# A change to a kernel

A Trainium2 kernel in raw Bass. Each change is traced through the code before it is run; then its result is given, and at the end why.

## The inputs

From the reference program:

~~~python
kernel_name = 'mk_seq_postln_d1_jaxref_r8_26aad3'
_drawn_inputs = setup_inputs
def setup_inputs(seed: int=0):
    np.random.seed(seed)
    _w = jnp.asarray
    def _L0_attn_setup():
        import jax, jax.numpy as jnp
        import numpy as np
        import math
        NUM_HEADS = 8
        D_HEAD = 128
        DEPTH = 1
        LAMBDA_INIT = 0.8 - 0.6 * math.exp(-0.3 * DEPTH)
        EPS = 1e-05
        key = jax.random.key(seed)
        ks = jax.random.split(key, 10)
        B, N, D = (2, 256, 128)
        s = 0.02
        return {'X': jax.random.normal(ks[0], (B, N, D), jnp.float32), 'Wq': jax.random.normal(ks[1], (2 * D_HEAD * NUM_HEADS, D), jnp.float32) * s, 'Wk': jax.random.normal(ks[2], (2 * D_HEAD * NUM_HEADS, D), jnp.float32) * s, 'Wv': jax.random.normal(ks[3], (2 * D_HEAD * NUM_HEADS, D), jnp.float32) * s, 'Wo': jax.random.normal(ks[4], (D, 2 * D_HEAD * NUM_HEADS), jnp.float32) * s, 'lambda_q1': jax.random.normal(ks[5], (NUM_HEADS, D_HEAD), jnp.float32) * 0.1, 'lambda_k1': jax.random.normal(ks[6], (NUM_HEADS, D_HEAD), jnp.float32) * 0.1, 'lambda_q2': jax.random.normal(ks[7], (NUM_HEADS, D_HEAD), jnp.float32) * 0.1, 'lambda_k2': jax.random.normal(ks[8], (NUM_HEADS, D_HEAD), jnp.float32) * 0.1, 'rms_scale': jnp.ones((2 * D_HEAD,), jnp.float32)}
    _L0_attn_in = _L0_attn_setup()
    def _L0_ffn_setup():
        import jax, jax.numpy as jnp
        import numpy as np
        NUM_EXPERTS = 8
        EXPERT_CAPACITY = 2.0
        key = jax.random.key(seed)
        k1, k2, k3, k4 = jax.random.split(key, 4)
        B, T, C, H, E = (4, 512, 128, 512, NUM_EXPERTS)
        x = jax.random.normal(k1, (B, T, C), jnp.float32)
        gate_w = jax.random.normal(k2, (C, E), jnp.float32) * 0.02
        w1 = jax.random.normal(k3, (E, C, H), jnp.float32) * 0.02
        w2 = jax.random.normal(k4, (E, H, C), jnp.float32) * 0.02
        return {'x': x, 'gate_w': gate_w, 'w1': w1, 'w2': w2}
    _L0_ffn_in = _L0_ffn_setup()
    _d = {'L0_attn_X': _L0_attn_in['X'], 'L0_attn_Wq': _L0_attn_in['Wq'], 'L0_attn_Wk': _L0_attn_in['Wk'], 'L0_attn_Wv': _L0_attn_in['Wv'], 'L0_attn_Wo': _L0_attn_in['Wo'], 'L0_attn_lambda_q1': _L0_attn_in['lambda_q1'], 'L0_attn_lambda_k1': _L0_attn_in['lambda_k1'], 'L0_attn_lambda_q2': _L0_attn_in['lambda_q2'], 'L0_attn_lambda_k2': _L0_attn_in['lambda_k2'], 'L0_attn_rms_scale': _L0_attn_in['rms_scale'], 'L0_ffn_gate_w': _L0_ffn_in['gate_w'], 'L0_ffn_w1': _L0_ffn_in['w1'], 'L0_ffn_w2': _L0_ffn_in['w2']}
    _x0 = _d['L0_attn_X']
    _d['L0_attn_X'] = jax.random.normal(jax.random.fold_in(jax.random.key(seed), 1), (2, 1024, 128), dtype=_x0.dtype)
    del _x0
    return _d
def setup_inputs(seed=0):
    import zlib
    import numpy as np
    out = dict(_drawn_inputs(seed))
    spreads = {'L0_attn_rms_scale': (1.0, 0.2)}
    factors = {'L0_attn_lambda_k2': 3.025, 'L0_ffn_gate_w': 5.373, 'L0_ffn_w1': 4.805, 'L0_ffn_w2': 4.739}
    for name, (base, spread) in spreads.items():
        noise = np.random.default_rng([zlib.crc32(name.encode()), seed]).standard_normal(out[name].shape)
        drawn = base * np.exp(spread * noise) if base else spread * noise
        out[name] = jnp.asarray(drawn.astype(out[name].dtype))
    for name, factor in factors.items():
        out[name] = (out[name] * factor).astype(out[name].dtype)
    return out
~~~

## The kernel

This version passes the check below. Parts that the changes do not touch are left out, as marked.

~~~python
import concourse.bass as bass
from concourse import mybir
from contextlib import ExitStack
import math
F32 = mybir.dt.float32
F32R = mybir.dt.float32r
I32 = mybir.dt.int32
ALU = mybir.AluOpType
ACT = mybir.ActivationFunctionType
AX = mybir.AxisListType
def need(eng, sem, value):
    if isinstance(value, int) and value <= 0:
        return
    eng.wait_ge(sem, value)
def build(nc, X, Wq, Wk, Wv, Wo, lq1, lk1, lq2, lk2, rms_scale, gate_w, w1, w2, out):
    B, N, D = X.shape
    H, DH = lq1.shape
    DV = 2 * DH
    E = gate_w.shape[1]
    F = w1.shape[2]
    P = 128
    QT = N // P
    KT = N // P
    TPH = B * QT
    GT = 4
    GPH = TPH // GT
    NC = 512
    NCH = N // NC
    CAP = int(2.0 * N / E)
    LAMBDA_INIT = 0.8 - 0.6 * math.exp(-0.3)
    SCALE = 1.0 / math.sqrt(DH)
# ... lines 32 to 37 stand in the diff
    LEVELS = 30 // LB
    LAG_T = 1
    LAG_U = 6
    LAG_O = 10
    LAG_Y = 11
# ... lines 43 to 45 left out
    with ctx:
        def sb(name, shape, dt=F32):
            return ctx.enter_context(nc.sbuf_tensor(name, shape, dt))
        def ps(name, shape, dt=F32):
            return ctx.enter_context(nc.psum_tensor(name, shape, dt))
        def sem(name):
            return ctx.enter_context(nc.semaphore(name))
        xres = sb("xres", [P, TPH, D])
        xk_hi = sb("xk_hi", [P, TPH, D], F32R)
        xk_lo = sb("xk_lo", [P, TPH, D], F32R)
        xt_hi = sb("xt_hi", [P, B * N], F32R)
        xt_lo = sb("xt_lo", [P, B * N], F32R)
        q_hi = sb("q_hi", [P, B, 2, N], F32R)
        q_lo = sb("q_lo", [P, B, 2, N], F32R)
        prob = sb("prob", [P, 2, 2, N])
        attn = sb("attn", [P, 2, N])
        at32 = sb("at32", [P, 2, N])
        at_hi = sb("at_hi", [P, 2, KT, NC], F32R)
        at_lo = sb("at_lo", [P, 2, KT, NC], F32R)
        u_hi = sb("u_hi", [P, NC], F32R)
        u_lo = sb("u_lo", [P, NC], F32R)
# ... lines 67 to 75 left out
        ww_hi = sb("ww_hi", [P, WWN], F32R)
        ww_lo = sb("ww_lo", [P, WWN], F32R)
        rms_c = sb("rms_c", [P, 2])
        rms_raw = sb("rms_raw", [P, 2])
        ident = sb("ident", [P, P])
# ... lines 81 to 89 left out
        psum1 = sb("psum1", [P, TPH])
# ... lines 91 to 93 left out
        osq = sb("osq", [P, 2, DV])
        ssq = sb("ssq", [P, 2])
        es1 = sb("es1", [P, 2])
        s1sq = sb("s1sq", [P, TPH])
        eps_c = sb("eps_c", [P, 1])
# ... lines 99 to 119 stand in the diff
        pr = sb("pr", [P, QT, R])
        pst = sb("pst", [P, 3, TPH])
        p_rows = weights[0:R, 0:N]
        rows = weights[:, N:2 * N]
        tie, cum = prob[:, 1, 0, :], prob[:, 1, 1, :]
        sel = sb("sel", [R, P])
        grp = sb("grp", [P, P])
        base = sb("base", [P, 1], I32)
        cand = sb("cand", [P, 1], I32)
        jcur = sb("jcur", [P, 1], I32)
        step = sb("step", [P, 1], I32)
        pw = sb("pw", [P, 1])
        cnt = sb("cnt", [P, 1])
        hit = sb("hit", [P, 1])
# ... lines 134 to 139 stand in the diff
        o_ps = ps("o_ps", [P, NC])
        x_in = [sem(f"x_in{b}") for b in range(B)]
        qk_in, vo_in, lam_in_s, rms_in = sem("qk_in"), sem("vo_in"), sem("lam_in_s"), sem("rms_in")
        const_ready = sem("const_ready")
        xt_ready, xt_hi_done, xt_split = sem("xt_ready"), sem("xt_hi_done"), sem("xt_split")
        xk_hi_done, xk_split = sem("xk_hi_done"), sem("xk_split")
        lam_prod, lam_sum, lam_exp, lam_diag, lam_ps = (
            sem("lam_prod"), sem("lam_sum"), sem("lam_exp"), sem("lam_diag"), sem("lam_ps"))
        lam_ready, lam_head, rms_ready = sem("lam_ready"), sem("lam_head"), sem("rms_ready")
        m_ready, m_hi_done, m_split = sem("m_ready"), sem("m_hi_done"), sem("m_split")
        q_ready, q_hi_done, q_split = sem("q_ready"), sem("q_hi_done"), sem("q_split")
        wt_ready, wt_hi_done, wt_split = sem("wt_ready"), sem("wt_hi_done"), sem("wt_split")
        wp_ready, wp_hi_done, wp_split, ww_installed = (
            sem("wp_ready"), sem("wp_hi_done"), sem("wp_split"), sem("ww_installed"))
        scores_ready, negmax_ready, prob_ready = sem("scores_ready"), sem("negmax_ready"), sem("prob_ready")
        rs2_ready, coef_ready, attn_ready = sem("rs2_ready"), sem("coef_ready"), sem("attn_ready")
        t_ready, t_copied, at_hi_done, at_split = sem("t_ready"), sem("t_copied"), sem("at_hi_done"), sem("at_split")
        u_ready, u_hi_done, u_split = sem("u_ready"), sem("u_hi_done"), sem("u_split")
        s1sq_ready = sem("s1sq_ready")
        o_ready, ssq_ready, es1_ready, var_ready, fac_ready, y_added = (
            sem("o_ready"), sem("ssq_ready"), sem("es1_ready"), sem("var_ready"), sem("fac_ready"), sem("y_added"))
        out_done = sem("out_done")
# ... lines 162 to 183 stand in the diff
        def exists(h, r, first):
            return not (first and r < 0)
        block = ctx.enter_context(nc.Block())
        def heads(eng, slot):
            for i in range(TPH):
                slot(0, i, True, False, False)
            with eng.Fori(1, H - 1) as h:
                for i in range(TPH):
                    slot(h, i, False, False, False)
            for i in range(TPH):
                slot(H - 1, i, False, True, False)
            for i in range(TPH, TPH + LAG_Y):
# ... lines 196 to 205 stand in the diff
                sp.dma_start(xres[:, b * QT:(b + 1) * QT, :],
                             X[b].rearrange("(t p) d -> p t d", p=P)).then_inc(x_in[b], 16)
            wq_v = Wq.rearrange("(h m e) d -> h e m d", m=2, e=P)
# ... lines 209 to 211 left out
            def load_qk(h):
                sp.dma_start(wq_s[:, :, :], wq_v[bass.ds(h, 1)].rearrange("a e m d -> (a e) m d")).then_inc(qk_in, 16)
                sp.dma_start(wk_s[:, :, :], wk_v[bass.ds(h, 1)].rearrange("a e m d -> (a e) m d")).then_inc(qk_in, 16)
# ... lines 215 to 221 left out
            with nc.allow_non_contiguous_dma(reason="256 numbers, once"):
                sp.dma_start(rms_raw[:, :], rms_scale.rearrange("(m e) -> e m", e=P)).then_inc(rms_in, 16)
            with sp.Fori(1, H) as h:
                sp.wait_ge(m_ready, h)
                load_qk(h)
                sp.wait_ge(wp_ready, h)
                load_vo(h)
            sp.dma_start(gate_s[:, :], gate_w).then_inc(gate_in, 16)
            w2_v = w2.rearrange("e (f p) c -> e p f c", p=P)
            def load_w1(e):
                sp.dma_start(w1_raw, w1[bass.ds(e, 1)].rearrange("a c f -> (a c) f")).then_inc(w1_in, 16)
# ... lines 233 to 258 stand in the diff
                             x1[:, b * QT:(b + 1) * QT, :]).then_inc(out_done, 16)
            sp.wait_ge(out_done, 16 * B)
        @block.gpsimd
        def _(pool):
            pool.memset(ident[:, :], 0.0).then_inc(const_ready, 1)
            pool.memset(ones[:, :], 1.0).then_inc(const_ready, 1)
            pool.memset(neg_half[:, :], -0.5).then_inc(const_ready, 1)
            pool.memset(eps_c[:, :], EPS * DV).then_inc(const_ready, 1)
            pool.wait_ge(const_ready, 4)
            pool.affine_select(out=ident[:, :], in_=ident[:, :], compare_op=ALU.not_equal, fill=1.0, base=0,
                               pattern=[[-1, P]], channel_multiplier=1).then_inc(const_ready, 1)
# ... lines 270 to 274 left out
            def slot(h, i, first, last, tail):
                t = TPH * h + i
                r = i - LAG_O
                if exists(h, r, first) and r < TPH:
                    tt, par = t - LAG_O, r % 2
# ... lines 280 to 292 left out
                if exists(h, r, first) and r < TPH:
                    tt, par, g = t - LAG_T, r % 2, (r // GT) % 2
# ... lines 295 to 301 left out
                    src = at32[:, par, :].rearrange("p (k q) -> p k q", q=P)
# ... lines 303 to 316 left out
            pool.memset(grp[:, :], 1.0).then_inc(sel_ready, 1)
            pool.memset(base[:, :], 0).then_inc(sel_ready, 1)
            pool.memset(pw[:, :], float(2 ** (LB * (LEVELS - 1)))).then_inc(sel_ready, 1)
            pool.iota(jcur[:, :], pattern=[[0, 1]], base=0, channel_multiplier=1).then_inc(sel_ready, 1)
            for n, (buf, pat, mult) in enumerate((
                    (sel[:, :], [[1, P]], -REP),
                    (grp[:, :].rearrange("p (g j) -> p g j", j=REP), [[-REP, R], [0, REP]], 1))):
                pool.wait_ge(sel_ready, 5 + 2 * n)
                pool.affine_select(out=buf, in_=buf, compare_op=ALU.is_ge, fill=0.0, base=0, pattern=pat,
                                   channel_multiplier=mult).then_inc(sel_ready, 1)
# ... lines 327 to 348 stand in the diff
        @block.scalar
        def _(act):
            for b in range(B):
                act.wait_ge(xt_ready, b + 1)
                act.activation(xt_hi[:, b * N:(b + 1) * N], ring[b][:, :], ACT.Copy).then_inc(xt_hi_done, 1)
            def q_round(h, which, maps=(0, 1)):
                for m in maps:
                    b = 1 if which == "b" else 0
                    for c in range(NCH):
                        cols = slice(c * NC, (c + 1) * NC)
# ... lines 359 to 363 left out
            def slot(h, i, first, last, tail):
# ... lines 365 to 388 left out
                if exists(h, r, first) and r < TPH:
                    tt = t - LAG_T
# ... lines 391 to 395 left out
                if exists(h, r, first) and r < TPH:
                    tt, par = t - LAG_O, r % 2
                    act.wait_ge(o_ready, tt + 1)
                    need(act, var_ready, tt - 1)
                    need(act, ssq_ready, tt - 1)
                    act.activation(osq[:, par, :], o_ps[:, 0:DV], ACT.Square,
                                   accum_out=ssq[:, par:par + 1]).then_inc(ssq_ready, 1)
            heads(act, slot)
            def ln_squares(n):
                b = n % B
                act.wait_ge(ln_cent, n + 1)
                act.activation(sq[:, b * QT:(b + 1) * QT, :], x1[:, b * QT:(b + 1) * QT, :],
                               ACT.Square).then_inc(ln_sq, 1)
# ... lines 409 to 432 stand in the diff
                act.activation(x1[:, b * QT:(b + 1) * QT, :], ring[b][:, :].rearrange("p (t d) -> p t d", d=D),
                               ACT.Copy).then_inc(back_copied, 1)
            for n in range(B, 2 * B):
                ln_squares(n)
        @block.vector
        def _(dve):
            for b in range(B):
                dve.wait_ge(x_in[b], 16)
                s = slice(b * QT, (b + 1) * QT)
                dve.tensor_copy(xk_hi[:, s, :], xres[:, s, :]).then_inc(xk_hi_done, 1)
# ... lines 443 to 447 left out
            def m_parts(h):
                dve.wait_ge(m_ready, h + 1)
                src = ring[0][:, 0:2 * D].rearrange("p (m d) -> p m d", m=2)
# ... lines 451 to 454 left out
            def q_parts(h, which, maps=(0, 1)):
                for m in maps:
                    b = 1 if which == "b" else 0
                    for c in range(NCH):
                        cols = slice(c * NC, (c + 1) * NC)
# ... lines 460 to 571 left out
            def layer_norm_end(n):
                s = slice((n % B) * QT, (n % B + 1) * QT)
                dve.wait_ge(ln_fac, n + 1)
                dve.scalar_tensor_tensor(out=x1[:, s, :], in0=x1[:, s, :], scalar=math.sqrt(D),
                                         in1=stat[:, 2, s].unsqueeze(2).broadcast_to([P, QT, D]),
                                         op0=ALU.mult, op1=ALU.mult).then_inc(ln_done, 1)
            def norms(n0):
# ... lines 579 to 582 left out
                for n in range(n0, n0 + B):
                    layer_norm_sums(n)
                for n in range(n0, n0 + B):
# ... lines 586 to 603 stand in the diff
                return a.unsqueeze(2).broadcast_to([P, TPH, E])
            dve.wait_ge(gate_ready, 1)
            dve.tensor_reduce(pst[:, 0, :], lg, axis=AX.X, op=ALU.max).then_inc(gate_step, 1)
            dve.wait_ge(gate_step, 1)
            dve.tensor_tensor(pv, lg, over_e(pst[:, 0, :]), ALU.subtract).then_inc(gate_step, 1)
# ... lines 609 to 612 left out
            dve.wait_ge(gate_step, 4)
            dve.tensor_tensor(pv, pv, over_e(pst[:, 2, :]), ALU.mult).then_inc(gate_step, 1)
            dve.wait_ge(prows_ready, 1)
# ... lines 616 to 622 stand in the diff
            with dve.Fori(0, LEVELS) as lv:
                dve.wait_ge(next_ready, 1 + 3 * lv)
                dve.tensor_tensor(cand[:, :], base[:, :], jcur[:, :], ALU.bitwise_or).then_inc(cand_ready, 1)
                dve.wait_ge(cand_ready, lv + 1)
                dve.tensor_scalar(tie, rows, cand[:, :].bitcast(F32), None, ALU.is_ge, ALU.add,
                                  accum_out=cnt[:, :]).then_inc(cnt_ready, 1)
                dve.tensor_scalar(jcur[:, :], jcur[:, :], LB, None,
                                  ALU.logical_shift_right).then_inc(next_ready, 1)
# ... lines 631 to 638 left out
            dve.wait_ge(next_ready, 1 + 3 * LEVELS)
            thr = base[:, :].bitcast(F32)
            dve.tensor_scalar(tie, rows, thr, None, ALU.is_gt, ALU.add, accum_out=cnt_gt[:, :]).then_inc(tie_step, 1)
            dve.wait_ge(tie_step, 1)
            dve.tensor_scalar(free_n[:, :], cnt_gt[:, :], -1.0, float(CAP), ALU.mult, ALU.add).then_inc(tie_step, 1)
            dve.tensor_scalar(tie, rows, thr, None, ALU.is_equal).then_inc(tie_step, 1)
            dve.wait_ge(tie_step, 3)
            dve.tensor_tensor_scan(cum, tie, tie, 0.0, ALU.add, ALU.max).then_inc(tie_step, 1)
            dve.wait_ge(tie_step, 4)
# ... lines 648 to 687 stand in the diff
        def _(pe):
            pe.wait_ge(const_ready, 5)
            for b in range(B):
                pe.wait_ge(x_in[b], 16)
                for j in range(QT):
                    last_t = pe.transpose(ring[b][:, j * P:(j + 1) * P], xres[:, b * QT + j, :], ident[:, :])
                last_t.then_inc(xt_ready, 1)
            def three(dst, a_hi, a_lo, b_hi, b_lo, start=True, stop=True):
                pe.matmul(dst, a_hi, b_hi, start=start, stop=False)
                pe.matmul(dst, a_hi, b_lo, start=False, stop=False)
                return pe.matmul(dst, a_lo, b_hi, start=False, stop=stop)
# ... lines 699 to 704 left out
            def q_product(h, which, maps=(0, 1)):
                b = 1 if which == "b" else 0
                for m in maps:
                    for c in range(NCH):
                        cols = slice(b * N + c * NC, b * N + (c + 1) * NC)
# ... lines 710 to 720 left out
            def slot(h, i, first, last, tail):
                t = TPH * h + i
                if not tail:
                    b, qt = i // QT, i % QT
                    q = slice(qt * P, (qt + 1) * P)
                    for m in range(2):
# ... lines 727 to 737 left out
                        for c in range(NCH):
# ... lines 739 to 742 left out
                            cols = slice(b * N + c * NC, b * N + (c + 1) * NC)
# ... lines 744 to 747 left out
                if exists(h, r, first) and r < TPH:
                    tt = t - LAG_T
                    pe.wait_ge(attn_ready, tt + 1)
                    need(pe, t_copied, tt)
                    for k in range(KT):
                        last_t = pe.transpose(t_ps[:, k * P:(k + 1) * P], attn[:, r % 2, k * P:(k + 1) * P],
# ... lines 754 to 777 left out
                if put_in[2]:
                    for m in range(2):
                        last_w = pe.matmul(ring[0][:, 0:D], wv_s[:, m, :], wot_s[:, m, :],
                                           start=(m == 0), stop=(m == 1))
# ... lines 782 to 787 stand in the diff
                if put_in[0]:
                    q_product(h, "b", (1,))
                if put_in[1]:
                    q_product(h + 1, "a", (1,))
                if put_in[2]:
                    pe.wait_ge(vo_in, 32 * (h + 1))
                    for m in range(2):
                        pe.transpose(ring[1][:, m * P:(m + 1) * P], wv_s[:, m, :], ident[:, :])
                    for m in range(2):
# ... lines 797 to 813 stand in the diff
                for j in range(QT):
                    last_t = pe.transpose(ring[b][:, j * P:(j + 1) * P], x1[:, b * QT + j, :], ident[:, :])
                last_t.then_inc(x1t_ready, 1)
            pe.wait_ge(gate_in, 16)
            pe.wait_ge(x1t_copied, B)
# ... lines 819 to 825 stand in the diff
            for j in range(QT):
                last_p = pe.transpose(t_ps[0:R, j * P:(j + 1) * P], pr[:, j, :], ident[:, :])
            last_p.then_inc(prows_ready, 1)
            pe.wait_ge(prows_copied, 1)
            pe.wait_ge(sel_ready, 9)
            for c in range(NCH):
                last_r = pe.matmul(t_ps[:, c * NC:(c + 1) * NC], sel[:, :], p_rows[:, c * NC:(c + 1) * NC],
                                   start=True, stop=True)
            last_r.then_inc(rows_ready, 1)
# ... lines 835 to 873 stand in the diff
                last_t.then_inc(back_ready, 1)
_INS = ["L0_attn_X", "L0_attn_Wq", "L0_attn_Wk", "L0_attn_Wv", "L0_attn_Wo", "L0_attn_lambda_q1",
# ... lines 876 to 892 left out
~~~

## The check

Each version is built for the chip and then run in the instruction-level simulator with its race detector on. The run must end, and the outputs must be finite and agree with the reference within bounds. A version can fail by a data race, a semaphore race, a deadlock, NaN or inf, wrong values, a read of memory that it has not written, or a refusal by the build. The simulator fills memory that was never written with NaN and refuses most reads of bytes that still belong to an earlier tile.

## Change 1, to the kernel above

~~~diff
--- before.py
+++ after.py
@@ -32,6 +32,9 @@
     EPS = 1e-5
     WWN = DV + D
     FT = F // P
+    CT = CAP // P
+    SL = B * CAP
+    assert CAP % P == 0 and SL == NC
     R = B * E
     REP = P // R
     LB = REP.bit_length() - 1
@@ -99,21 +102,32 @@
         var_o = sb("var_o", [P, 2])
         fac = sb("fac", [P, 2])
         x1 = xres
-        x1t = prob[:, 0].rearrange("p m n -> p (m n)")
-        acc_t = prob[:, 1].rearrange("p m n -> p (m n)")
+        acc_t = prob[:, 0].rearrange("p m n -> p (m n)")
         sq = attn[:, :, :].rearrange("p a n -> p (a n)").rearrange("p (t d) -> p t d", d=D)
-        gelu = attn
+        x1_hi, x1_lo = xk_hi, xk_lo
         w1_raw = at32[:, 0, 0:F]
         w2_raw = at32[:, 0, F:2 * F]
-        prod = at32[:, 1, :]
-        w1_hi = xk_hi[:, 0:FT, :]
-        w1_lo = xk_lo[:, 0:FT, :]
-        w2_hi = xk_hi[:, FT:2 * FT, :]
-        w2_lo = xk_lo[:, FT:2 * FT, :]
-        g_hi = at_hi[:, :, :, :].rearrange("p b (f c) n -> p b f c n", c=NCH)
-        g_lo = at_lo[:, :, :, :].rearrange("p b (f c) n -> p b f c n", c=NCH)
+        w1_hi, w2_hi = (xt_hi[:, n * F:(n + 1) * F].rearrange("p (f c) -> p f c", c=P) for n in range(2))
+        w1_lo, w2_lo = (xt_lo[:, n * F:(n + 1) * F].rearrange("p (f c) -> p f c", c=P) for n in range(2))
+        gat = at_hi[:, 0].rearrange("p k n -> p (k n)").rearrange("p (b t s) -> p b t s", b=B, s=CAP)
+        sca = at_lo[:, 0].rearrange("p k n -> p (k n)").rearrange("p (b s t) -> p b s t", b=B, t=N)
+        xs_hi, xs_lo = u_hi, u_lo
+        gelu = attn[:, :, :].rearrange("p a (c n) -> p (a c) n", n=SL)
+        g_hi = q_hi[:, 0].rearrange("p m (c n) -> p (m c) n", n=SL)
+        g_lo = q_lo[:, 0].rearrange("p m (c n) -> p (m c) n", n=SL)
+        yt = osq[:, :, :].rearrange("p a n -> p (a n)")
+        y_hi = q_hi[:, 1, 0, 0:SL].rearrange("p (s d) -> p s d", d=D)
+        y_lo = q_lo[:, 1, 0, 0:SL].rearrange("p (s d) -> p s d", d=D)
+        prod = at32[:, 1, :].rearrange("p (a n) -> p a n", n=NC)
         weights = sb("weights", [P, B * N])
-        tick = sb("tick", [P, B, FT])
+        slot_of = prob[:, 1].rearrange("p m n -> p (m n)")
+        slot_row = sb("slot_row", [P, CAP])
+        slot_col = sb("slot_col", [P, CT])
+        slot_row_i = sb("slot_row_i", [P, CAP], I32)
+        slot_col_i = sb("slot_col_i", [P, CT], I32)
+        slot_tok = sb("slot_tok", [P, QT, R])
+        slot_e = sb("slot_e", [P, QT, B])
+        tick = sb("tick", [P, B])
         gate_s = sb("gate_s", [D, E])
         stat = sb("stat", [P, 4, TPH])
         ln_eps = sb("ln_eps", [P, TPH])
@@ -134,6 +148,7 @@
         cnt_gt = sb("cnt_gt", [P, 1])
         free_n = sb("free_n", [P, 1])
         w_dram = nc.dram_tensor("w_dram", (R, N), F32).ap()
+        slot_dram = nc.dram_tensor("slot_dram", (R, N), F32).ap()
         ring = [ps("ring_a", [P, N]), ps("ring_b", [P, N])]
         t_ps = ps("t_ps", [P, N])
         u_ps = ps("u_ps", [P, NC])
@@ -162,22 +177,28 @@
         eps_ready, ln_sum, ln_mean, ln_cent, ln_sq, ln_ssq, ln_var, ln_fac, ln_done = (
             sem("eps_ready"), sem("ln_sum"), sem("ln_mean"), sem("ln_cent"), sem("ln_sq"), sem("ln_ssq"),
             sem("ln_var"), sem("ln_fac"), sem("ln_done"))
-        gate_in, x1t_ready, x1t_copied, x1t_hi_done, x1t_split, acc_ready = (
-            sem("gate_in"), sem("x1t_ready"), sem("x1t_copied"), sem("x1t_hi_done"), sem("x1t_split"),
-            sem("acc_ready"))
+        gate_in, x1t_ready, x1t_copied, x1_hi_done, x1_split = (
+            sem("gate_in"), sem("x1t_ready"), sem("x1t_copied"), sem("x1_hi_done"), sem("x1_split"))
         gate_ready, gate_step, gate_exp, prows_ready, prows_copied, rows_ready, rows_copied = (
             sem("gate_ready"), sem("gate_step"), sem("gate_exp"), sem("prows_ready"), sem("prows_copied"),
             sem("rows_ready"), sem("rows_copied"))
         sel_ready, base_ready, cand_ready, cnt_ready, hit_ready, votes_ready, step_ready = (
             sem("sel_ready"), sem("base_ready"), sem("cand_ready"), sem("cnt_ready"), sem("hit_ready"),
             sem("votes_ready"), sem("step_ready"))
-        next_ready, tie_step, w_stored, w_in = (
-            sem("next_ready"), sem("tie_step"), sem("w_stored"), [sem("w_in0"), sem("w_in1")])
+        next_ready, tie_step, w_stored, slots_stored = (
+            sem("next_ready"), sem("tie_step"), sem("w_stored"), sem("slots_stored"))
+        w_in, slots_in = [sem(f"w_in{b}") for b in range(B)], [sem(f"slots_in{b}") for b in range(B)]
+        slot_tok_ready, slot_tok_copied, slot_e_ready, gat_ready, sca_ready = (
+            sem("slot_tok_ready"), sem("slot_tok_copied"), sem("slot_e_ready"), sem("gat_ready"),
+            sem("sca_ready"))
         w1_in, w2_in, w1_hi_done, w1_split, w2_hi_done, w2_split = (
             sem("w1_in"), sem("w2_in"), sem("w1_hi_done"), sem("w1_split"), sem("w2_hi_done"), sem("w2_split"))
-        up_ready, gelu_ready, g_hi_done, g_split, down_ready, prod_ready, acc_added = (
-            sem("up_ready"), sem("gelu_ready"), sem("g_hi_done"), sem("g_split"), sem("down_ready"),
-            sem("prod_ready"), sem("acc_added"))
+        xs_ready, xs_hi_done, xs_lo_done, up_ready, gelu_ready, g_hi_done, g_split = (
+            sem("xs_ready"), sem("xs_hi_done"), sem("xs_lo_done"), sem("up_ready"), sem("gelu_ready"),
+            sem("g_hi_done"), sem("g_split"))
+        down_ready, yt_copied, y_ready, y_hi_done, y_split, out_ready, prod_ready, acc_added = (
+            sem("down_ready"), sem("yt_copied"), sem("y_ready"), sem("y_hi_done"), sem("y_split"),
+            sem("out_ready"), sem("prod_ready"), sem("acc_added"))
         back_ready, back_copied, ticked = sem("back_ready"), sem("back_copied"), sem("ticked")
         def q_index(h, which, m):
             return 4 * h + (2 if which == "b" else 0) + m
@@ -196,10 +217,13 @@
                 slot(H - 1, i, False, True, True)
         def experts(eng, step_of):
             step_of(0, True, False)
-            with eng.Fori(1, E - 1) as e:
+            step_of(1, False, False)
+            with eng.Fori(2, E - 1) as e:
                 step_of(e, False, False)
             step_of(E - 1, False, False)
             step_of(E, False, True)
+        def is_at(e, n):
+            return isinstance(e, int) and e == n
         @block.sync
         def _(sp):
             for b in range(B):
@@ -233,26 +257,35 @@
             def load_w2(e):
                 sp.dma_start(w2_raw.rearrange("p (f c) -> p f c", f=FT),
                              w2_v[bass.ds(e, 1)].rearrange("a p f c -> (a p) f c")).then_inc(w2_in, 16)
-            def load_weights(e, b):
-                src = w_dram.rearrange("(b e) n -> b e n", b=B)[b][bass.ds(e, 1), :]
-                sp.dma_start(weights[:, b * N:(b + 1) * N],
-                             src.rearrange("a n -> (a n)").partition_broadcast(P)).then_inc(w_in[b], 16)
+            def load_row(dst, rows_d, e, b, came):
+                src = rows_d.rearrange("(b e) n -> b e n", b=B)[b][bass.ds(e, 1), :]
+                sp.dma_start(dst[:, b * N:(b + 1) * N],
+                             src.rearrange("a n -> (a n)").partition_broadcast(P)).then_inc(came[b], 16)
             sp.wait_ge(at_split, H * TPH)
             load_w1(0)
             load_w2(0)
-            sp.wait_ge(tie_step, 7)
+            sp.wait_ge(rows_copied, 1)
             sp.dma_start(w_dram, rows[0:P:REP, :]).then_inc(w_stored, 16)
+            sp.wait_ge(tie_step, 8)
+            sp.dma_start(slot_dram, cum[0:P:REP, :]).then_inc(slots_stored, 16)
+            sp.wait_ge(slots_stored, 16)
+            sp.wait_ge(slot_tok_ready, 1)
+            for b in range(B):
+                load_row(slot_of, slot_dram, 0, b, slots_in)
             sp.wait_ge(w_stored, 16)
             for b in range(B):
-                load_weights(0, b)
+                load_row(weights, w_dram, 0, b, w_in)
             with sp.Fori(0, E - 1) as e:
                 sp.wait_ge(w1_split, e + 1)
                 load_w1(e + 1)
+                for b in range(B):
+                    sp.wait_ge(sca_ready, 2 * e + b + 1)
+                    load_row(slot_of, slot_dram, e + 1, b, slots_in)
                 sp.wait_ge(w2_split, e + 1)
                 load_w2(e + 1)
                 for b in range(B):
-                    sp.wait_ge(prod_ready, 2 * e + b + 1)
-                    load_weights(e + 1, b)
+                    sp.wait_ge(prod_ready, 2 * NCH * e + NCH * (b + 1))
+                    load_row(weights, w_dram, e + 1, b, w_in)
             for b in range(B):
                 sp.wait_ge(ln_done, B + b + 1)
                 sp.dma_start(out[b].rearrange("(t p) d -> p t d", p=P),
@@ -327,22 +360,37 @@
                 pool.wait_ge(sel_ready, 6 + 2 * n)
                 pool.affine_select(out=buf, in_=buf, compare_op=ALU.is_ge, fill=0.0, base=REP - 1,
                                    pattern=[[-a, c] for a, c in pat], channel_multiplier=-mult).then_inc(sel_ready, 1)
+            pool.iota(slot_row_i[:, :], pattern=[[1, CAP]], base=1, channel_multiplier=0).then_inc(sel_ready, 1)
+            pool.iota(slot_col_i[:, :], pattern=[[P, CT]], base=1, channel_multiplier=1).then_inc(sel_ready, 1)
             for n in range(B):
                 ln_factors(n)
-            def g_round(e, b):
-                for f in range(FT):
-                    n = 2 * FT * e + FT * b + f
-                    pool.wait_ge(gelu_ready, n + 1)
-                    if f == 0:
-                        need(pool, down_ready, 2 * (e - 1) + b + 1)
-                    pool.tensor_tensor(tick[:, b, f:f + 1], eps_c[:, 0:1], eps_c[:, 0:1],
-                                       ALU.mult).then_inc(ticked, 1)
-                    pool.tensor_scalar(g_hi[:, b, f, :, :], gelu[:, f % 2, :].rearrange("p (c n) -> p c n", c=NCH),
-                                       1.0, 0.0, ALU.mult, ALU.add).then_inc(g_hi_done, 1)
+            for b in range(B):
+                s = slice(b * QT, (b + 1) * QT)
+                pool.wait_ge(x1_hi_done, b + 1)
+                pool.tensor_tensor(x1_lo[:, s, :], x1[:, s, :], x1_hi[:, s, :].bitcast(F32),
+                                   ALU.subtract).then_inc(x1_split, 1)
+            def add_out(e):
+                for k in range(B * NCH):
+                    n = B * NCH * e + k
+                    pool.wait_ge(prod_ready, n + 1)
+                    c = slice(k * NC, (k + 1) * NC)
+                    pool.tensor_tensor(acc_t[:, c], acc_t[:, c], prod[:, k % 2, :], ALU.add).then_inc(acc_added, 1)
+            def scatter_ones(e):
+                for b in range(B):
+                    pool.wait_ge(slots_in[b], 16 * (e + 1))
+                    need(pool, out_ready, B * NCH * (e - 1) + NCH * (b + 1))
+                    pool.tensor_tensor(tick[:, b:b + 1], eps_c[:, 0:1], eps_c[:, 0:1], ALU.mult).then_inc(ticked, 1)
+                    for j in range(CT):
+                        last_c = pool.tensor_scalar(sca[:, b, j, :], slot_of[:, b * N:(b + 1) * N],
+                                                    slot_col[:, j:j + 1], None, ALU.is_equal)
+                    last_c.then_inc(sca_ready, 1)
             def ffn(e, first, tail):
+                if not first:
+                    add_out(e - 1)
+                else:
+                    pool.wait_ge(slot_tok_copied, 3)
                 if not tail:
-                    for b in range(B):
-                        g_round(e, b)
+                    scatter_ones(e)
             experts(pool, ffn)
             for n in range(B, 2 * B):
                 ln_factors(n)
@@ -409,24 +457,50 @@
             for n in range(B):
                 ln_squares(n)
             for b in range(B):
-                c = slice(b * N, (b + 1) * N)
                 act.wait_ge(x1t_ready, b + 1)
-                act.activation(x1t[:, c], ring[b][:, :], ACT.Copy).then_inc(x1t_copied, 1)
-                act.activation(xt_hi[:, c], ring[b][:, :], ACT.Copy).then_inc(x1t_hi_done, 1)
+                act.activation(acc_t[:, b * N:(b + 1) * N], ring[b][:, :], ACT.Copy).then_inc(x1t_copied, 1)
+            for b in range(B):
+                s = slice(b * QT, (b + 1) * QT)
+                act.activation(x1_hi[:, s, :], x1[:, s, :], ACT.Copy).then_inc(x1_hi_done, 1)
             act.wait_ge(gate_step, 2)
             act.activation(pr[:, :, :], pr[:, :, :], ACT.Exp).then_inc(gate_exp, 1)
-            act.wait_ge(x1t_copied, B)
-            act.wait_ge(tie_step, 7)
-            act.activation(acc_t, x1t, ACT.Copy).then_inc(acc_ready, 1)
+            def w_round(raw, hi, came, used, hi_done, e):
+                act.wait_ge(came, 16 * (e + 1))
+                if not is_at(e, 0):
+                    act.wait_ge(*used)
+                act.activation(hi, raw.rearrange("p (f c) -> p f c", c=P), ACT.Copy).then_inc(hi_done, 1)
+            def xs_round(e):
+                act.wait_ge(xs_ready, 2 * (e + 1) - 1)
+                if not is_at(e, 0):
+                    act.wait_ge(up_ready, FT * e)
+                act.activation(xs_hi[:, :], u_ps[:, :], ACT.Copy).then_inc(xs_hi_done, 1)
+            w_round(w1_raw, w1_hi, w1_in, None, w1_hi_done, 0)
+            w_round(w2_raw, w2_hi, w2_in, None, w2_hi_done, 0)
+            xs_round(0)
             def ffn(e, first, tail):
                 if tail:
                     return
-                for b in range(B):
-                    for f in range(FT):
-                        n = 2 * FT * e + FT * b + f
-                        act.wait_ge(up_ready, n + 1)
-                        need(act, g_split, n - 1)
-                        act.activation(gelu[:, f % 2, :], ring[f % 2][:, :], ACT.Gelu).then_inc(gelu_ready, 1)
+                for f in range(FT):
+                    n = FT * e + f
+                    act.wait_ge(up_ready, n + 1)
+                    need(act, g_split, n - FT + 1)
+                    act.activation(gelu[:, f, :], ring[0][:, (f % 2) * SL:(f % 2 + 1) * SL],
+                                   ACT.Gelu).then_inc(gelu_ready, 1)
+                    act.wait_ge(gelu_ready, n + 1)
+                    need(act, down_ready, e)
+                    act.activation(g_hi[:, f, :], gelu[:, f, :], ACT.Copy).then_inc(g_hi_done, 1)
+                if not is_at(e, E - 1):
+                    w_round(w1_raw, w1_hi, w1_in, (up_ready, FT * (e + 1)), w1_hi_done, e + 1)
+                    xs_round(e + 1)
+                act.wait_ge(down_ready, e + 1)
+                need(act, y_ready, e)
+                act.activation(yt, t_ps[:, 0:SL], ACT.Copy).then_inc(yt_copied, 1)
+                if not is_at(e, E - 1):
+                    w_round(w2_raw, w2_hi, w2_in, (down_ready, e + 1), w2_hi_done, e + 1)
+                act.wait_ge(y_ready, e + 1)
+                need(act, out_ready, B * NCH * e)
+                act.activation(y_hi, t_ps[:, NC:NC + SL].rearrange("p (s d) -> p s d", d=D),
+                               ACT.Copy).then_inc(y_hi_done, 1)
             experts(act, ffn)
             for b in range(B):
                 act.wait_ge(back_ready, b + 1)
@@ -586,18 +660,10 @@
                     layer_norm_end(n)
             dve.wait_ge(y_added, H * TPH)
             norms(0)
-            def w_parts(raw, hi, lo, came, hi_done, split, e):
-                v = raw.rearrange("p (f c) -> p f c", c=P)
-                dve.wait_ge(came, 16 * (e + 1))
-                dve.tensor_copy(hi, v).then_inc(hi_done, 1)
+            def w_lower(raw, hi, lo, hi_done, split, e):
                 dve.wait_ge(hi_done, e + 1)
-                dve.tensor_tensor(lo, v, hi.bitcast(F32), ALU.subtract).then_inc(split, 1)
-            w_parts(w1_raw, w1_hi, w1_lo, w1_in, w1_hi_done, w1_split, 0)
-            for b in range(B):
-                c = slice(b * N, (b + 1) * N)
-                dve.wait_ge(x1t_hi_done, b + 1)
-                dve.tensor_tensor(xt_lo[:, c], ring[b][:, :], xt_hi[:, c].bitcast(F32),
-                                  ALU.subtract).then_inc(x1t_split, 1)
+                dve.tensor_tensor(lo, raw.rearrange("p (f c) -> p f c", c=P), hi.bitcast(F32),
+                                  ALU.subtract).then_inc(split, 1)
             lg = o_ps[:, 0:QT * R].rearrange("p (t b e) -> p (t b) e", b=B, e=E)
             pv = pr[:, :, :].rearrange("p t (b e) -> p (t b) e", e=E)
             def over_e(a):
@@ -616,7 +682,9 @@
             dve.tensor_copy(p_rows, t_ps[0:R, :]).then_inc(prows_copied, 1)
             dve.wait_ge(rows_ready, 1)
             dve.tensor_copy(rows, t_ps[:, :]).then_inc(rows_copied, 1)
-            dve.wait_ge(sel_ready, 9)
+            dve.wait_ge(sel_ready, 11)
+            dve.tensor_copy(slot_row[:, :], slot_row_i[:, :]).then_inc(slot_tok_copied, 1)
+            dve.tensor_copy(slot_col[:, :], slot_col_i[:, :]).then_inc(slot_tok_copied, 1)
             dve.tensor_scalar(jcur[:, :], jcur[:, :], REP - 1, LB * (LEVELS - 1), ALU.bitwise_and,
                               ALU.logical_shift_left).then_inc(next_ready, 1)
             dve.wait_ge(rows_copied, 1)
@@ -648,40 +716,67 @@
             dve.scalar_tensor_tensor(out=tie, in0=cum, scalar=free_n[:, :], in1=tie, op0=ALU.is_gt,
                                      op1=ALU.mult).then_inc(tie_step, 1)
             dve.wait_ge(tie_step, 5)
-            dve.scalar_tensor_tensor(out=cum, in0=rows, scalar=thr, in1=tie, op0=ALU.is_ge,
+            dve.scalar_tensor_tensor(out=tie, in0=rows, scalar=thr, in1=tie, op0=ALU.is_ge,
                                      op1=ALU.subtract).then_inc(tie_step, 1)
             dve.wait_ge(tie_step, 6)
-            dve.tensor_tensor(rows, rows, cum, ALU.mult).then_inc(tie_step, 1)
-            def g_rest(e, b):
-                for f in range(FT):
-                    n = 2 * FT * e + FT * b + f
-                    dve.wait_ge(g_hi_done, n + 1)
-                    dve.tensor_tensor(g_lo[:, b, f, :, :], gelu[:, f % 2, :].rearrange("p (c n) -> p c n", c=NCH),
-                                      g_hi[:, b, f, :, :].bitcast(F32), ALU.subtract).then_inc(g_split, 1)
-            def add_unit(e, b):
-                u = 2 * e + b
-                c = slice(b * N, (b + 1) * N)
-                dve.wait_ge(w_in[b], 16 * (e + 1))
-                dve.wait_ge(down_ready, u + 1)
-                need(dve, acc_added, u)
-                dve.tensor_tensor(prod, t_ps[:, :], weights[:, c], ALU.mult).then_inc(prod_ready, 1)
-                dve.wait_ge(prod_ready, u + 1)
-                if b == 0 and isinstance(e, int) and e == 0:
-                    dve.wait_ge(acc_ready, 1)
-                dve.tensor_tensor(acc_t[:, c], acc_t[:, c], prod, ALU.add).then_inc(acc_added, 1)
+            dve.tensor_tensor_scan(cum, tie, tie, 0.0, ALU.add, ALU.max).then_inc(tie_step, 1)
+            dve.wait_ge(tie_step, 7)
+            dve.tensor_tensor(cum, cum, tie, ALU.mult).then_inc(tie_step, 1)
+            def gather_ones(e):
+                if not is_at(e, 0):
+                    dve.wait_ge(xs_ready, 2 * e)
+                need(dve, gat_ready, 2 * e)
+                dve.tensor_copy(slot_e[:, :, :].rearrange("p t (b a) -> p t b a", a=1),
+                                slot_tok[:, :, :].rearrange("p t (b e) -> p t b e", e=E)[:, :, :, bass.ds(e, 1)]
+                                ).then_inc(slot_e_ready, 1)
+                dve.wait_ge(slot_e_ready, e + 1)
+                for b in range(B):
+                    for j in range(QT):
+                        last_c = dve.tensor_scalar(gat[:, b, j, :], slot_row[:, :], slot_e[:, j, b:b + 1], None,
+                                                   ALU.is_equal)
+                    last_c.then_inc(gat_ready, 1)
+            def xs_lower(e):
+                dve.wait_ge(xs_ready, 2 * (e + 1))
+                if not is_at(e, 0):
+                    dve.wait_ge(up_ready, FT * e)
+                dve.tensor_copy(xs_lo[:, :], o_ps[:, :]).then_inc(xs_lo_done, 1)
+            def weighted(e):
+                for k in range(B * NCH):
+                    n, b = B * NCH * e + k, k // NCH
+                    if k % NCH == 0:
+                        dve.wait_ge(w_in[b], 16 * (e + 1))
+                    dve.wait_ge(out_ready, n + 1)
+                    need(dve, acc_added, n - 1)
+                    dve.tensor_tensor(prod[:, k % 2, :], ring[1][:, (k % 2) * NC:(k % 2 + 1) * NC],
+                                      weights[:, k * NC:(k + 1) * NC], ALU.mult).then_inc(prod_ready, 1)
+            dve.wait_ge(slot_tok_ready, 1)
+            dve.tensor_copy(slot_tok[:, :, :], t_ps[:, :].rearrange("p (t r j) -> p t r j", r=R, j=REP)[:, :, :, 0]
+                            ).then_inc(slot_tok_copied, 1)
+            dve.wait_ge(slot_tok_copied, 3)
+            gather_ones(0)
+            w_lower(w1_raw, w1_hi, w1_lo, w1_hi_done, w1_split, 0)
+            w_lower(w2_raw, w2_hi, w2_lo, w2_hi_done, w2_split, 0)
+            xs_lower(0)
             def ffn(e, first, tail):
                 if not tail:
-                    g_rest(e, 0)
+                    if not is_at(e, E - 1):
+                        gather_ones(e + 1)
+                    for f in range(FT):
+                        n = FT * e + f
+                        dve.wait_ge(g_hi_done, n + 1)
+                        dve.tensor_tensor(g_lo[:, f, :], gelu[:, f, :], g_hi[:, f, :].bitcast(F32),
+                                          ALU.subtract).then_inc(g_split, 1)
+                    if not is_at(e, E - 1):
+                        w_lower(w1_raw, w1_hi, w1_lo, w1_hi_done, w1_split, e + 1)
+                        xs_lower(e + 1)
                 if not first:
-                    add_unit(e - 1, 1)
-                if tail:
-                    return
-                w_parts(w2_raw, w2_hi, w2_lo, w2_in, w2_hi_done, w2_split, e)
-                g_rest(e, 1)
-                if not (isinstance(e, int) and e == E - 1):
-                    dve.wait_ge(up_ready, 2 * FT * (e + 1))
-                    w_parts(w1_raw, w1_hi, w1_lo, w1_in, w1_hi_done, w1_split, e + 1)
-                add_unit(e, 0)
+                    weighted(e - 1)
+                if not tail:
+                    if not is_at(e, E - 1):
+                        w_lower(w2_raw, w2_hi, w2_lo, w2_hi_done, w2_split, e + 1)
+                    dve.wait_ge(y_hi_done, e + 1)
+                    dve.tensor_tensor(y_lo, t_ps[:, NC:NC + SL].rearrange("p (s d) -> p s d", d=D),
+                                      y_hi.bitcast(F32), ALU.subtract).then_inc(y_split, 1)
             experts(dve, ffn)
             norms(B)
         @block.tensor
@@ -782,6 +877,17 @@
                     last_w.then_inc(wp_ready, 1)
                 if put_in[3]:
                     m_product(h + 1)
+                r = i - LAG_O
+                if exists(h, r, first) and r < TPH:
+                    tt, j = t - LAG_O, r % GT
+                    g = GPH * h + r // GT
+                    if j == 0:
+                        pe.wait_ge(u_split, g + 1)
+                    if r == 0:
+                        pe.wait_ge(ww_installed, 2 * (h + 1))
+                    need(pe, y_added, tt)
+                    q = slice(j * P, (j + 1) * P)
+                    three(o_ps[:, 0:WWN], u_hi[:, q], u_lo[:, q], ww_hi[:, :], ww_lo[:, :]).then_inc(o_ready, 1)
                 put_in = [i == AT_QB[1] and not tail, i == AT_QA[1] and not last, i == AT_WT and not tail]
                 if any(put_in):
                     pe.wait_ge(prob_ready, 2 * t + 2)
@@ -797,17 +903,6 @@
                         last_w = pe.transpose(ring[1][:, NC + m * P:NC + (m + 1) * P], wo_s[:, m * P:(m + 1) * P],
                                               ident[:, :])
                     last_w.then_inc(wt_ready, 1)
-                r = i - LAG_O
-                if exists(h, r, first) and r < TPH:
-                    tt, j = t - LAG_O, r % GT
-                    g = GPH * h + r // GT
-                    if j == 0:
-                        pe.wait_ge(u_split, g + 1)
-                    if r == 0:
-                        pe.wait_ge(ww_installed, 2 * (h + 1))
-                    need(pe, y_added, tt)
-                    q = slice(j * P, (j + 1) * P)
-                    three(o_ps[:, 0:WWN], u_hi[:, q], u_lo[:, q], ww_hi[:, :], ww_lo[:, :]).then_inc(o_ready, 1)
             heads(pe, slot)
             for b in range(B):
                 pe.wait_ge(ln_done, b + 1)
@@ -819,7 +914,7 @@
             for b in range(B):
                 for j in range(QT):
                     last_g = pe.matmul(o_ps[:, j * R + b * E:j * R + (b + 1) * E],
-                                       x1t[:, b * N + j * P:b * N + (j + 1) * P], gate_s[:, :],
+                                       acc_t[:, b * N + j * P:b * N + (j + 1) * P], gate_s[:, :],
                                        start=True, stop=True)
             last_g.then_inc(gate_ready, 1)
             pe.wait_ge(gate_step, 5)
@@ -835,39 +930,72 @@
             with pe.Fori(0, LEVELS) as lv:
                 pe.wait_ge(hit_ready, lv + 1)
                 pe.matmul(u_ps[:, 0:1], grp[:, :], hit[:, :], start=True, stop=True).then_inc(votes_ready, 1)
-            pe.wait_ge(x1t_split, B)
-            def up(e, b):
+            pe.wait_ge(tie_step, 8)
+            for j in range(QT):
+                last_t = pe.transpose(t_ps[:, j * P:(j + 1) * P], cum[:, j * P:(j + 1) * P], ident[:, :])
+            last_t.then_inc(slot_tok_ready, 1)
+            def gather(e):
+                for part, (dst, src) in enumerate(((u_ps, x1_hi), (o_ps, x1_lo))):
+                    for b in range(B):
+                        if part == 0:
+                            pe.wait_ge(gat_ready, 2 * e + b + 1)
+                        if b == 0 and not is_at(e, 0):
+                            pe.wait_ge((xs_hi_done, xs_lo_done)[part], e)
+                        for j in range(QT):
+                            last_x = pe.matmul(dst[:, b * CAP:(b + 1) * CAP], src[:, b * QT + j, :],
+                                               gat[:, b, j, :], start=(j == 0), stop=(j == QT - 1))
+                    last_x.then_inc(xs_ready, 1)
+            def up(e):
+                pe.wait_ge(w1_split, e + 1)
+                pe.wait_ge(xs_hi_done, e + 1)
+                pe.wait_ge(xs_lo_done, e + 1)
                 for f in range(FT):
-                    n = 2 * FT * e + FT * b + f
-                    if b == 0 and f == 0:
-                        pe.wait_ge(w1_split, e + 1)
-                    need(pe, gelu_ready, n - 1)
-                    for c in range(NCH):
-                        cols = slice(b * N + c * NC, b * N + (c + 1) * NC)
-                        last_h = three(ring[f % 2][:, c * NC:(c + 1) * NC], w1_hi[:, f, :], w1_lo[:, f, :],
-                                       xt_hi[:, cols], xt_lo[:, cols])
-                    last_h.then_inc(up_ready, 1)
-            def down(e, b):
+                    need(pe, gelu_ready, FT * e + f - 1)
+                    three(ring[0][:, (f % 2) * SL:(f % 2 + 1) * SL], w1_hi[:, f, :], w1_lo[:, f, :],
+                          xs_hi[:, :], xs_lo[:, :]).then_inc(up_ready, 1)
+            def down(e):
                 pe.wait_ge(w2_split, e + 1)
-                need(pe, prod_ready, 2 * e + b)
+                need(pe, yt_copied, e)
                 for f in range(FT):
-                    pe.wait_ge(g_split, 2 * FT * e + FT * b + f + 1)
-                    for c in range(NCH):
-                        last_d = three(t_ps[:, c * NC:(c + 1) * NC], w2_hi[:, f, :], w2_lo[:, f, :],
-                                       g_hi[:, b, f, c, :], g_lo[:, b, f, c, :],
-                                       start=(f == 0), stop=(f == FT - 1))
+                    pe.wait_ge(g_split, FT * e + f + 1)
+                    last_d = three(t_ps[:, 0:SL], w2_hi[:, f, :], w2_lo[:, f, :], g_hi[:, f, :], g_lo[:, f, :],
+                                   start=(f == 0), stop=(f == FT - 1))
                 last_d.then_inc(down_ready, 1)
+            def y_slots(e):
+                pe.wait_ge(yt_copied, e + 1)
+                need(pe, y_split, e)
+                for j in range(B * CT):
+                    last_t = pe.transpose(t_ps[:, NC + j * P:NC + (j + 1) * P], yt[:, j * P:(j + 1) * P],
+                                          ident[:, :])
+                last_t.then_inc(y_ready, 1)
+            def scatter(e):
+                pe.wait_ge(y_split, e + 1)
+                for k in range(B * NCH):
+                    n, b, c = B * NCH * e + k, k // NCH, k % NCH
+                    if c == 0:
+                        pe.wait_ge(sca_ready, 2 * e + b + 1)
+                    need(pe, prod_ready, n - 1)
+                    for j in range(CT):
+                        for part, y_part in enumerate((y_hi, y_lo)):
+                            last_o = pe.matmul(ring[1][:, (k % 2) * NC:(k % 2 + 1) * NC], y_part[:, b * CT + j, :],
+                                               sca[:, b, j, c * NC:(c + 1) * NC],
+                                               start=(j == 0 and part == 0), stop=(j == CT - 1 and part == 1))
+                    last_o.then_inc(out_ready, 1)
+            pe.wait_ge(x1_split, B)
+            gather(0)
             def ffn(e, first, tail):
                 if not tail:
-                    up(e, 0)
+                    up(e)
+                    if not is_at(e, E - 1):
+                        gather(e + 1)
+                    down(e)
                 if not first:
-                    down(e - 1, 1)
+                    scatter(e - 1)
                 if not tail:
-                    up(e, 1)
-                    down(e, 0)
+                    y_slots(e)
             experts(pe, ffn)
             for b in range(B):
-                pe.wait_ge(acc_added, 2 * E - 1 + b)
+                pe.wait_ge(acc_added, B * NCH * (E - 1) + NCH * (b + 1))
                 for j in range(QT):
                     last_t = pe.transpose(ring[b][:, j * P:(j + 1) * P],
                                           acc_t[:, b * N + j * P:b * N + (j + 1) * P], ident[:, :])
~~~

### Trace

1. Hunks in order.
 - Constants: adds CT = 2, SL = 512, and an assert (CAP = 256, NC = 512, so it holds).
 - Buffers: `acc_t` moves to `prob[:, 0]`. `x1_hi/lo` sit on `xk_hi/lo`, w1/w2 parts on `xt_hi/lo`, `gat` on `at_hi[:, 0]`, `sca` on `at_lo[:, 0]`, `xs` on `u_hi/lo`. g and y parts sit on `q_hi/lo`, `yt` on `osq`, `slot_of` on `prob[:, 1]`. New small slot tensors appear.
 - DRAM: `slot_dram` is added.
 - Semaphores: new names for slots, gather, scatter, y and out.
 - `experts` peels e = 1 as well; `is_at` is added.
 - sync: `load_row`, the w_dram store on `rows_copied`, a slot store, and a new loop with waits on `sca_ready` and `prod_ready`.
 - gpsimd: two iotas, x1_lo, `add_out`, `scatter_ones`.
 - scalar: x1 copies, `w_round`, `xs_round`, a new `ffn`.
 - vector: `w_lower`, slot numbers, `gather_ones`, `xs_lower`, `weighted`, a new `ffn`.
 - tensor: the o_ps product moves up inside `slot`; slot transposes, `gather`, `y_slots`, `scatter` are new, and `up` and `down` are rewritten.

2. Shapes. `at_hi[:, 0]` holds 8*512 = 4096 elements, and gat needs 2*8*256 = 4096. `sca` needs 2*2*1024 = 4096. `g_hi` is 2*1024 = 4*512. `y_hi` is 512 = 4*128. `yt` is 2*256 = 512. `xt_hi` holds 2048 and w1, w2 take 1024. All views fit.

3. Do the slot numbers mean what the one-hots expect? `tie` becomes the 0/1 selection, the scan counts it, and `cum*tie` gives 1..256 on chosen tokens and 0 elsewhere. `slot_row_i` has base 1 over 256 columns; `slot_col_i` is 1 + p + 128j. Both are copied to fp32 after `sel_ready` 11, which is 9 earlier increments plus two iotas. PE waits for `sel_ready` 9, which the iotas follow; GPSIMD is FIFO per core, so the ninth increment still comes after the selects. Numbers and count agree.

4. Does an early DMA overwrite something live? `slot_of` covers `tie` and `cum`. The sync engine waits on `tie_step` 8, then `slots_stored` 16, then `slot_tok_ready` 1, so the DVE writes, the DRAM store and the PE transposes of `cum` are complete. `weights` covers `rows` and `p_rows`; the rows readers ended by `tie_step` 6, and `w_stored` 16 is awaited. The store at `rows_copied` 1 only shares reads, because DVE no longer writes `rows`. No conflict here.

5. PSUM for the gather. u_ps takes b = 0 in columns 0:256 and b = 1 in 256:512, one group after the other. The second `start` clears bits and not data, as the Trainium skill's PSUM page states, and the first group is already finished. ACT reads u_ps after `xs_ready` 2e+1, and PE rewrites it after `xs_hi_done` e. DVE reads o_ps after `xs_ready` 2e+2, and PE rewrites it after `xs_lo_done` e. The banks are held apart.

6. Trip e = 0 of the expert phase. The prologue does w1 and w2 rounding and lowering for index 0, then xs 0. PE runs up(0), gather(1), down(0), y_slots(0). ACT in ffn(0) needs w1 index 1: `act.wait_ge(came, 16 * (e + 1))` with index 1 is `w1_in` 32, the second load. The sync loop at e = 0 passes `w1_split` 1 and issues that load. It then needs `sca_ready` 1 and 2, from Pool `scatter_ones(0)`, whose `slots_in` 16 is met and whose `out_ready` waits are negative or zero for e = 0: 4*(-1) + 2 = -2 and 4*(-1) + 4 = 0. It then passes `w2_split` 1 and issues load_w2(1). Everything that PE, ACT, DVE and Pool do in this trip can finish: DVE lowers w1(1), xs 1, w2(1) and y 0.

7. Where does the sync engine stand at the end of its e = 0 trip? It executes
 `sp.wait_ge(prod_ready, 2 * NCH * e + NCH * (b + 1))`
 with e = 0, b = 0, so `prod_ready` 2, before loading weights(1). `prod_ready` is incremented only in `weighted`, on DVE.

8. When does DVE reach `weighted(0)`? In ffn(1), under `if not first: weighted(e - 1)`. Ahead of it in the same ffn(1) come `gather_ones(2)`, four g_lo subtracts, then
 `w_lower(w1_raw, w1_hi, w1_lo, w1_hi_done, w1_split, e + 1)`
 and `xs_lower(e + 1)`. With e = 1 the lowering index is 2, and `dve.wait_ge(hi_done, e + 1)` is `w1_hi_done` 3. DVE has one in-order queue, so `weighted(0)` is behind that wait.

9. Who gives `w1_hi_done` 3? Index 0 comes from the prologue, index 1 from ACT ffn(0), index 2 from ACT ffn(1): `w_round(w1_raw, w1_hi, w1_in, (up_ready, FT * (e + 1)), w1_hi_done, e + 1)`. Its first wait is `w1_in` 16*3 = 48, the third load.

10. Who issues the third load of w1? `load_w1(0)` before the loop is the first, `load_w1(e + 1)` at sync e = 0 the second, and at sync e = 1 the third. Sync reaches e = 1 only after its e = 0 trip is over, and that trip's end waits for `prod_ready` 2 and then 4. Could a different increment of `w1_in` serve? Only `load_w1` touches it in the printed lines, with 16 each, so it stays at 32.

11. The ring closes: sync (`prod_ready` 2) waits on DVE `weighted(0)`, which is behind DVE (`w1_hi_done` 3), which waits on ACT (`w1_in` 48), which waits on sync. No data-dependent timing enters it. In the removed code `add_unit(e - 1, 1)` came before the w1 `w_parts` of index e+1, and `add_unit(e, 0)` came after it but waited on `prod_ready` values one trip earlier than the matching load; the new `weighted(e - 1)` comes after the lowering.

12. Do the other engines free it? PE in ffn(1) does up(1) on `w1_split` 2, gather(2), down(1) on `w2_split` 2, and scatter(0) on `y_split` 1, where `need(pe, prod_ready, n - 1)` blocks at n = 2 on `prod_ready` 1. Pool in ffn(1) sits in `add_out(0)` on `prod_ready` 1. Neither increments `prod_ready` or `w1_in`, so both only join the wait.

13. Remaining places before the hang. The moved o_ps product keeps its waits `u_split`, `ww_installed` and `y_added`, none of which need the put-in block now behind it, as far as the printed lines go. `x1_lo` is written by Pool after `x1_hi_done`, and PE waits `x1_split` 2. gelu reuse waits `g_split` n-3, g_hi reuse waits `down_ready` e. In ring[0], `gelu_ready` n-1 protects the half. t_ps uses bank 0 for down and bank 1 for y. No race appears before the stall.

14. Forecast: the run stops in expert 1 with sync, DVE and ACT waiting on each other on every schedule. The attention phase and expert 0 raise nothing earlier, so the hang should be met first.

Verdict before the run: it deadlocks (chance of passing: 3 in 100).

### Result

The version deadlocked.

~~~text
DeadlockException: Deadlock detected!
simulate(): machine quiescent with 26 timeline(s) still parked — deadlock:
  core 0 I-137: parked on SemWait { wait: SyncWait { sync_type: semaphore, id: 214, ant_name: Some("prod_ready"), wait_mode: sem_ge_reg, wait_value: None, wait_reg: Some("SP_tmp_134") }, receive_overhead_ns: 0 }
  core 0 I-2097: parked on SemWait { wait: SyncWait { sync_type: semaphore, id: 195, ant_name: Some("w1_in"), wait_mode: sem_ge_imm, wait_value: Some(48), wait_reg: None }, receive_overhead_ns: 4 }
  core 0 I-3488: parked on SemWait { wait: SyncWait { sync_type: semaphore, id: 197, ant_name: Some("w1_hi_done"), wait_mode: sem_ge_imm, wait_value: Some(3), wait_reg: None }, receive_overhead_ns: 7 }
  core 0 I-5999: parked on SemWait { wait: SyncWait { sync_type: semaphore, id: 214, ant_name: Some("prod_ready"), wait_mode: sem_ge_imm, wait_value: Some(1), wait_reg: None }, receive_overhead_ns: 29 }
[cut]
~~~

## Trying a fix

Step 11 found this ring. The message shows it: sync on `prod_ready`, ACT on `w1_in` 48, DVE on `w1_hi_done` 3; I-5999 on `prod_ready` 1 fits Pool's `add_out(0)`. The list is cut. `weighted(e - 1)` must precede the lowering of w1 for e + 1.

~~~diff
--- before.py
+++ after.py
@@ -767,11 +767,10 @@
                         dve.tensor_tensor(g_lo[:, f, :], gelu[:, f, :], g_hi[:, f, :].bitcast(F32),
                                           ALU.subtract).then_inc(g_split, 1)
-                    if not is_at(e, E - 1):
-                        w_lower(w1_raw, w1_hi, w1_lo, w1_hi_done, w1_split, e + 1)
-                        xs_lower(e + 1)
                 if not first:
                     weighted(e - 1)
                 if not tail:
                     if not is_at(e, E - 1):
+                        w_lower(w1_raw, w1_hi, w1_lo, w1_hi_done, w1_split, e + 1)
+                        xs_lower(e + 1)
                         w_lower(w2_raw, w2_hi, w2_lo, w2_hi_done, w2_split, e + 1)
                     dve.wait_ge(y_hi_done, e + 1)
~~~

In `ffn(1)`, `weighted(0)` now needs only `scatter(0)`, `add_out(0)` and the first weights. `scatter(0)` follows `up(1)`, `gather(2)` and `down(1)`, whose inputs come from trip 0 or from DVE work still ahead of `weighted(0)`. Sync can then load w1 for expert 2. The later `xs_lower` keeps its counts and delays only the next `up`. The main risk is a race or wrong values in the later experts, which the hang hid. Chance of passing: 84 in 100.

The patched version passed the check.

The pass confirms that the new order cures the hang, in the simulator only, as the patched version was not run on a chip. "must precede" is too strong: a sync loop that issued `load_w1(e + 2)` before waiting on expert e's `prod_ready` would break the ring too. I-5999 also fits PE's `scatter(0)`. The inputs of `down(1)` also include `g_hi`, which ACT writes in `ffn(1)` ahead of its wait for `w1_in` 48. `xs_lower` has no part in the ring; the patch moves it along with DVE's lowering of w1, and both now stand behind `weighted(e - 1)`.

## Why change 1 failed

The rule comes from the code: each engine runs its queue in order, so a cycle of waits through such queues can never be met. Before the change, `add_unit(e - 1, 1)` stood ahead of the w1 parts of index e + 1, and sync issued the load needed ahead of `add_unit(e, 0)` earlier in the same trip. A chip would hang as well: the Trainium skill's page on debugging hangs lists unsatisfiable semaphore waits as a cause.

The trace in hindsight. Steps 7 to 11 decided the case, and the verdict was right.

Step 11 is false in one aside: `add_unit(e, 0)` "waited on `prod_ready` values one trip earlier than the matching load". Its `prod_ready` wait was for 2e + 1, its own increment. What kept it free was that `load_w1(e + 1)` preceded the `prod_ready` 2e + 1 wait in sync trip e.

Step 12 gives two waits on `prod_ready` 1, Pool's and PE's, and the printed part of the message does not name the engine of its one. Step 13 on the moved `o_ps` product rested on left-out lines; the patched version keeps that move, and its pass shows no failure there in the simulator.

To carry over. When one queue feeds several prefetch streams in a fixed order and a consumer's work is delayed by one trip, list for each wait in that queue what its producer must finish first, and check that no load needed by that work, or by anything ahead of it in its own queue, stands behind the wait.
